# A change to a kernel

A Trainium2 kernel in raw Bass. Each change is traced through the code before it is run; then its result is given, and at the end why.

## The inputs

From the reference program:

~~~python
kernel_name = 'mk_gnn_resnorm_d2_gnn_r32_9b8321'
~~~

The reference program's inputs, by name, type and shape:

~~~text
x: float32 [3125, 128]
src: int32 [103125]
dst: int32 [103125]
edge_type_8: int32 [103125]
edge_weight: float32 [103125]
L0_gnn_conv_w: float32 [3, 128, 128]
L0_gnn_conv_b: float32 [3, 128]
L0_gnn_lin_w: float32 [128, 512]
L0_gnn_lin_b: float32 [128]
L1_gnn_bases: float32 [4, 128, 128]
L1_gnn_w_comp: float32 [8, 4]
~~~

## The kernel

This version passes the check below. Parts that the changes do not touch are left out, as marked.

~~~python
import concourse.bass as bass
from concourse import mybir
from contextlib import ExitStack
def build_program(nc, x, src, dst, etype, eweight, conv_w, conv_b, lin_w, lin_b, bases, w_comp, out):
    fp32, bf16 = mybir.dt.float32, mybir.dt.bfloat16
    i32, u32 = mybir.dt.int32, mybir.dt.uint32
    ALU = mybir.AluOpType
    ACT = mybir.ActivationFunctionType
    AX = mybir.AxisListType
    ds = bass.ds
    P = 128
    N, D = x.shape
    E = src.shape[0]
    LAYERS = conv_w.shape[0]
    RELS, NB = w_comp.shape
    BLK = 125
    NBLK = N // BLK
    ROWL = E // BLK
    TILES = -(-E // P)
    TPB = 33
    NCHK = -(-TILES // TPB)
    LTILES = TILES - TPB * (NCHK - 1)
    LNODES = N - P * (NCHK - 1)
    PADN = 4095
    assert N == NBLK * BLK and E == ROWL * BLK and 0 < LNODES <= P
    BW = 5
    QW = BW * NBLK
    WIN = 256
    WUSE = WIN - 1
    UB = 5
    NBUK = UB * P
    SSTEP = 165
    NSMP = E // SSTEP // BLK
    GRP = 4
    GN = GRP * BW
    NGRP = -(-(N // BW) // GRP)
    CH = 480
    GPC = CH // GN
    NCH = -(-N // CH)
    LASTG = NGRP - GPC * (NCH - 1)
    CW = [CH] * (NCH - 1) + [N - CH * (NCH - 1)]
    SW = [CH] * (NCH - 1) + [LASTG * GN]
    COFF = [CH * NBLK * c for c in range(NCH)]
    ADJ = COFF[-1] + NBLK * SW[-1]
    UBT = 4
    NUB = -(-NBLK // UBT)
    WN = 48
    WBACK = 21
    LO = [P * j // TPB - WBACK for j in range(TPB)]
    MAGIC = 12582912.0
    EPS = 1e-5
    BIG = 6 * P
    TURNS = [0] + [(GPC if c < NCH - 1 else LASTG) // GRP - 1 for c in range(1, NCH)]
    MOSTS = [sum(TURNS[0:c + 1]) for c in range(NCH)] + [sum(TURNS) + 1]
    TAILR = TILES - BIG
    LEFT = E - (TILES - 1) * P
    ctx = ExitStack()
    with ctx:
        def sb(name, shape, dt):
            return ctx.enter_context(nc.sbuf_tensor(name, shape, dt))
        def sem(name):
            return ctx.enter_context(nc.semaphore(name))
        arena = sb("arena", [P, ADJ], bf16)
        hT = sb("hT", [P, N], fp32)
        dinv_all = sb("dinv_all", [P, N], fp32)
        u = sb("u", [P, NBLK, 3, D], bf16)
        work = sb("work", [P, 3, UBT * D], fp32)
        wT = sb("wT", [P, LAYERS, D], fp32)
        linT = sb("linT", [P, LAYERS + 1, D], fp32)
        convb = sb("convb", [P, LAYERS], fp32)
        ident = sb("ident", [P, P], fp32)
        ones = sb("ones", [P, P], bf16)
        onesf = sb("onesf", [P, 1], fp32)
        dinv_col = sb("dinv_col", [P, NBLK], fp32)
        thr_g = sb("thr_g", [P, UB], fp32)
        idx_s = sb("idx_s", [P, UB], u32)
        idx_w = sb("idx_w", [P, UB], u32)
        pos = sb("pos", [P, 3, UB], fp32)
        deg = sb("deg", [P, UB, BW], fp32)
        flag = sb("flag", [P, 1], i32)
        epst = sb("epst", [P, 1], fp32)
        compB = sb("compB", [P, RELS * NB], fp32)
        adj = arena[:, ADJ // 2:ADJ].bitcast(mybir.dt.float8e5)
        adj_codes = arena[:, ADJ // 2:ADJ].bitcast(mybir.dt.uint8)
        CODE8 = 0x48
        def carve(byte, cols, dt, size):
            return arena[:, byte // 2:(byte + cols * size) // 2].bitcast(dt)
        dstP = carve(0, ROWL, i32, 4)
        thr = carve(3300 + 28, NBUK, fp32, 4)
        cmp = arena[:, 3200:3200 + UB * NBUK].rearrange("p (k g) -> p k g", k=UB)
        samp = carve(12800, 32, fp32, 4)
        swin = carve(13056, UB * SSTEP, i32, 4).rearrange("p (b e) -> p b e", b=UB)
        swinf = carve(16384, UB * SSTEP, fp32, 4).rearrange("p (b e) -> p b e", b=UB)
        EW = UB * WIN
        dwin = carve(20480, EW, i32, 4).rearrange("p (b e) -> p b e", b=UB)
        ewin = carve(25600, EW, i32, 4).rearrange("p (b e) -> p b e", b=UB)
        dwf = carve(30720, EW, fp32, 4).rearrange("p (b e) -> p b e", b=UB)
# ... lines 98 to 100 left out
        RAW = 7 * P
        raws = [carve(72000 + 3584 * a, RAW, dt, 4).rearrange("p (b e) -> p b e", b=7)
                for a, dt in enumerate((i32, i32, i32, fp32))]
        rawf = [carve(86400 + 3584 * a, RAW, fp32, 4).rearrange("p (b e) -> p b e", b=7) for a in range(3)] + [raws[3]]
        edgeT = [carve(97280 + 3328 * a, TILES, dt, 4) for a, dt in enumerate((fp32, u32, fp32, fp32))]
        baseT = carve(110720, TILES, fp32, 4)
        dlT = carve(114048, TILES, fp32, 4)
        inT = carve(117376, TILES, fp32, 4)
        wst = carve(121600, LAYERS * D, fp32, 4).rearrange("p (l d) -> p l d", l=LAYERS)
        lst = carve(123392, (LAYERS + 1) * D, fp32, 4)
        iota_f = carve(126976, P, fp32, 4)
        xst = carve(COFF[-1] * 2, NBLK * D, fp32, 4).rearrange("p (s d) -> p s d", s=NBLK)
        SLOTS = 4
        uflat = arena[:, 50304 // 2:(50304 + 7168 + 16384) // 2]
        sT = [uflat[:, 1280 * a:1280 * (a + 1)] for a in range(2)]
        identb = arena[:, 47616 // 2:47616 // 2 + P]
        totals = carve(47872, 4, fp32, 4)
        flagf = carve(47904, 4, fp32, 4)
        most = sb("most", [P, 40], fp32)
        largest = sb("largest", [P, 1], fp32)
        OHC = 2 * P * GRP * 2
        hot = [[uflat[:, 3584 + OHC * (2 * s + a):3584 + OHC * (2 * s + a + 1)].rearrange("p (j v t) -> p j v t", v=P, t=2)
                for a in range(2)] for s in range(SLOTS // 2)]
        iota_v = uflat[:, 2560:2560 + 2 * P].rearrange("p (v t) -> p v t", t=2)
        RB = CH * NBLK * 2
        h_old = [carve(RB * l, N, fp32, 4) for l in range(LAYERS)]
        basesS = carve(12544, NB * D, fp32, 4).rearrange("p (b d) -> p b d", b=NB)
        srcI = carve(14592, TILES, u32, 4)
        dl = carve(17920, TILES, fp32, 4)
        wE = carve(RB + 12544, TILES, fp32, 4)
        tyE = carve(RB + 15872, TILES, fp32, 4)
        linbB = carve(RB + 19200, D, fp32, 4)
        coef = carve(3 * RB, TILES * NB, fp32, 4).rearrange("p (t b) -> p t b", b=NB)
        relw = carve(3 * RB + 13312, TILES, fp32, 4)
        xb = carve(4 * RB, NBLK * D, fp32, 4).rearrange("p (s d) -> p s d", s=NBLK)
        acc = carve(4 * RB + 12800, NB * P, fp32, 4)
        carry = carve(4 * RB + 14848, NB * P, fp32, 4)
# ... lines 138 to 148 left out
        MS = 3
# ... lines 150 to 171 left out
        table_d = nc.dram_tensor("table_scratch", [N, D], fp32, kind="Internal").ap()
        dinv_d = nc.dram_tensor("dinv_scratch", [NBUK * BW], fp32, kind="Internal").ap()
        edge_d = [nc.dram_tensor(f"edge_scratch{a}", [P, TILES], dt, kind="Internal").ap()
                  for a, dt in enumerate((fp32, u32, fp32, fp32, fp32))]
        h_d = [nc.dram_tensor(f"h_scratch{l}", [P, N], fp32, kind="Internal").ap() for l in range(LAYERS)]
        x1_d = nc.dram_tensor("x1_scratch", [N, D], fp32, kind="Internal").ap()
        ps = ctx.enter_context(nc.psum_tensor("ps", [P, 8, 512], fp32))
# ... lines 179 to 183 left out
        s_const = sem("constants_made")
# ... lines 185 to 195 left out
        s_sq = sem("sqrt_ready")
        s_dinv = sem("dinv_ready")
        s_dinvd = sem("dinv_stored")
        s_dinvl = sem("dinv_columns_loaded")
        s_dinva = sem("dinv_rows_loaded")
        s_dl = sem("window_places_ready")
        s_edst = sem("edges_stored")
        s_tot = sem("totals_ready")
        s_totp = sem("totals_summed")
        s_hot = sem("onehots_ready")
        s_blk = sem("bucket_blocks_ready")
        s_adj = sem("adjacency_written")
        s_most = sem("largest_counts_known")
        s_w = sem("hw_ready")
        s_uf = sem("u_scaled")
        s_hi = sem("u_part0")
        s_r1 = sem("u_rest1")
        s_mid = sem("u_part1")
        s_u = sem("u_ready")
        s_agg = sem("aggregated")
        s_rd = sem("aggregate_read")
        s_exp = sem("exp_ready")
        s_h = sem("h_ready")
        s_hs = sem("h_stored")
        s_back = [sem(f"reloaded{r}") for r in range(6)]
# ... lines 221 to 243 left out
        s_ach = sem("act_chain")
# ... lines 245 to 270 left out
        GG = TPB // 3
        NJ = 2 + 8 + NCH + 6
        def cover(j):
            need = min(N, (j + 1) * UBT * BLK)
            return -(-need // CH)
        def blocks_of(j):
            return range(UBT * j, min(NBLK, UBT * (j + 1)))
        def agg_bank(l, c):
            return c % 3 if l == 0 else c % 5
        block = ctx.enter_context(nc.Block())
        GC = UBT * BLK
        GW = [min(N, GC * (c + 1)) - GC * c for c in range(NUB)]
        PASSES = 1 + LAYERS + NB
# ... lines 284 to 300 left out
        def general_pool(pool):
            pool.wait_ge(s_x1d, 16 * NUB)
            nc.gpsimd.iota(g_iota[:, :], pattern=[[1, N]], base=0, channel_multiplier=0, allow_small_or_imprecise_dtypes=True).then_inc(e_io, 1)
            nc.gpsimd.memset(g_rows[:, :], 1.0).then_inc(e_io, 1)
            nc.gpsimd.memset(g_zero[:, :], 0.0).then_inc(e_io, 1)
            nc.gpsimd.memset(g_nop[:, :], 0.0).then_inc(e_nop, 1)
            for p in range(1, PASSES):
                table = table_d if p <= LAYERS else x1_d
# ... lines 309 to 312 left out
                with pool.Fori(0, TILES) as t:
                    pool.wait_ge(e_idx, t + (TILES * (p - 1) + 1))
                    pool.wait_ge(e_nop, t + (TILES * (p - 1) + 1))
                    nc.gpsimd.tensor_tensor(g_nop[:, 0:1], epst[:, 0:1], epst[:, 0:1], ALU.add).then_inc(e_nop, 1)
                    nc.gpsimd.indirect_dma_start(out=g_rows[:, :], out_offset=None, in_=table,
                                                 in_offset=bass.IndirectOffsetOnAxis(ap=g_idx1[:, 0:1], axis=0)).then_inc(e_ga[p - 1], 16)
        def general_act(act):
            act.wait_ge(e_mm, TILES + 1)
            for c in range(NUB):
                ins = nc.scalar.activation(dinv_all[:, GC * c:GC * c + GW[c]], ps[:, c, 0:GW[c]], ACT.Sqrt, bias=onesf[:, 0:1])
                ins.then_inc(e_sq, 1)
            for l in range(LAYERS):
                for c in range(NUB):
                    act.wait_ge(e_min, NUB * l + c + 1)
                    nc.scalar.activation(work[:, 1, 0:GW[c]], work[:, 1, 0:GW[c]], ACT.Exp).then_inc(e_exp, 1)
            for r in range(2):
                act.wait_ge(e_var, r + 1)
                nc.scalar.activation(g_std[0:BLK, 0:NBLK], g_mv[0:BLK, :, 1], ACT.Sqrt, bias=epst[0:BLK, 0:1]).then_inc(e_std, 1)
        def general_dve(dve, link):
            V = nc.vector
# ... lines 333 to 342 left out
            def onehots(p):
                with dve.Fori(0, TILES) as t:
                    dve.wait_ge(e_mm, t + ((TILES + 1) * p + 1))
                    if p > 0:
                        V.tensor_copy(g_idx1[:, 0:1], g_src[:, ds(t, 1)]).then_inc(e_idx, 1)
                    if p <= LAYERS:
                        V.tensor_scalar(g_hot[:, :], g_iota[:, :], g_dst[:, ds(t, 1)], None, ALU.is_equal).then_inc(e_hot, 1)
                    else:
                        co = g_coef[:, ds(t, 1), p - 1 - LAYERS]
                        V.tensor_scalar(g_hot[:, :], g_iota[:, :], g_dst[:, ds(t, 1)], co, ALU.is_equal, ALU.mult).then_inc(e_hot, 1)
                dve.wait_ge(e_mm, (TILES + 1) * (p + 1))
            onehots(0)
# ... lines 355 to 357 left out
            for l in range(LAYERS):
                link(V.tensor_copy(g_h[l][:, :], hT[:, :]))
                V.tensor_tensor(g_hs[:, :], hT[:, :], dinv_all[:, :], ALU.mult).then_inc(e_hs, 1)
                for j in range(NUB):
                    b0, nb = blocks_of(j)[0], len(blocks_of(j))
# ... lines 363 to 367 left out
                for c in range(NUB):
# ... lines 369 to 371 left out
                    link(V.tensor_tensor(z, ps[:, c, 0:w], dinv_all[:, at:at + w], ALU.mult))
                    V.tensor_scalar(m, z, bias, 0.0, ALU.add, ALU.min).then_inc(e_min, 1)
                    link(V.tensor_scalar(z, z, bias, 0.0, ALU.add, ALU.max))
                    link(V.tensor_tensor(h, h, z, ALU.add))
# ... lines 376 to 379 left out
            def take(n, j, into):
                b0, nb = blocks_of(j)[0], len(blocks_of(j))
                dve.wait_ge(e_lin, NUB * n + j + 1)
                o = into[0:BLK, b0:b0 + nb, :]
                V.tensor_tensor(o, ps[0:BLK, 7, 0:nb * D].rearrange("p (s d) -> p s d", d=D), o, ALU.add).then_inc(e_lc, 1)
            def norm(r, v):
                for s in range(NBLK):
                    link(V.bn_stats(g_bn[0:BLK, 0:6], v[0:BLK, s, :]))
                    ins = V.bn_aggr(g_mv[0:BLK, s, :], g_bn[0:BLK, 0:6])
                    ins.then_inc(e_var, 1) if s == NBLK - 1 else link(ins)
                dve.wait_ge(e_std, r + 1)
                link(V.reciprocal(g_std[0:BLK, 0:NBLK], g_std[0:BLK, 0:NBLK]))
                for s in range(NBLK):
                    ins = V.tensor_scalar(v[0:BLK, s, :], v[0:BLK, s, :], g_mv[0:BLK, s, 0:1], g_std[0:BLK, s:s + 1], ALU.subtract, ALU.mult)
                    ins.then_inc((e_x1, e_y)[r], 1) if s == NBLK - 1 else link(ins)
            for j in range(NUB):
                take(0, j, g_xb)
# ... lines 397 to 410 left out
        def general_pe(pe):
            T = nc.tensor
            pe.wait_ge(e_io, 3)
            pe.wait_ge(e_ld, 16 * 8)
            def tiles(p):
                with pe.Fori(0, TILES) as t:
                    if p > 0:
                        pe.wait_ge(e_ga[p - 1], t * 16 + 16)
                    pe.wait_ge(e_hot, t + (TILES * p + 1))
                    for c in range(NUB):
                        last = T.matmul(ps[:, c, 0:GW[c]], g_rows[:, :], g_hot[:, GC * c:GC * c + GW[c]],
                                        start=False, stop=False, skip_group_check=True)
                    last.then_inc(e_mm, 1)
            def clear():
                for c in range(NUB):
                    last = T.matmul(ps[:, c, 0:GW[c]], g_zero[:, :], g_iota[:, 0:GW[c]],
                                    start=True, stop=False, skip_group_check=True)
                last.then_inc(e_mm, 1)
# ... lines 429 to 467 left out
        def _(sp):
# ... lines 469 to 513 left out
            FULL = P * (NCHK - 1)
# ... lines 515 to 517 left out
            with sp.If(covered == 1):
# ... lines 519 to 521 left out
                with sp.Fori(0, NCHK - 1) as c:
                    sp.wait_ge(s_y, c + 1)
                    sp.dma_start(out_v[ds(c, 1), :, :].rearrange("s p d -> (s p) d"), ystage[:, 0, :]).then_inc(s_out, 16)
                sp.wait_ge(s_y, NCHK)
                sp.dma_start(out[FULL:N, :], ystage[0:LNODES, 0, :]).then_inc(s_out, 16)
                sp.wait_ge(s_out, 16 * NCHK)
            with sp.Else():
                general_sp(sp)
        @block.gpsimd
        def _(pool):
            for a in range(4):
                nc.gpsimd.memset(raws[a][:, 6, :], PADN if a == 0 else 0).then_inc(s_pad, 1)
            nc.gpsimd.iota(thr[:, :], pattern=[[BW, NBUK]], base=0, channel_multiplier=0, allow_small_or_imprecise_dtypes=True).then_inc(s_iota, 1)
            nc.gpsimd.iota(thr_g[:, :], pattern=[[BW * P, UB]], base=0, channel_multiplier=BW, allow_small_or_imprecise_dtypes=True).then_inc(s_iota, 1)
            nc.gpsimd.iota(iota_f[:, :], pattern=[[1, P]], base=0, channel_multiplier=-1, allow_small_or_imprecise_dtypes=True).then_inc(s_iota, 1)
            nc.gpsimd.iota(iota_v[:, :, :], pattern=[[1, P], [0, 2]], base=0, channel_multiplier=0, allow_small_or_imprecise_dtypes=True).then_inc(s_iota, 1)
            nc.gpsimd.iota(baseT[:, :], pattern=[[P, TILES]], base=0, channel_multiplier=0, allow_small_or_imprecise_dtypes=True).then_inc(s_iota, 1)
            nc.gpsimd.memset(ones[:, :], 1.0).then_inc(s_const, 1)
            nc.gpsimd.memset(onesf[:, :], 1.0).then_inc(s_const, 1)
            nc.gpsimd.memset(epst[:, :], EPS).then_inc(s_const, 1)
            nc.gpsimd.memset(dwin[:, :, WUSE:WIN], 0).then_inc(s_const, 1)
            nc.gpsimd.memset(ewin[:, :, WUSE:WIN], 0).then_inc(s_const, 1)
            edges_of = [a.rearrange("(n o) -> n o", o=1) for a in (dst, src)]
            pool.wait_ge(s_idxs, 1)
            for b in range(UB):
                nc.gpsimd.indirect_dma_start(out=swin[:, b, :], out_offset=None, in_=edges_of[0],
                                             in_offset=bass.IndirectOffsetOnAxis(ap=idx_s[:, b:b + 1], axis=0)).then_inc(s_swin, 16)
            pool.wait_ge(s_idxw, 1)
            for b in range(UB):
                for a, win in enumerate((dwin, ewin)):
                    nc.gpsimd.indirect_dma_start(out=win[:, b, 0:WUSE], out_offset=None, in_=edges_of[a],
                                                 in_offset=bass.IndirectOffsetOnAxis(ap=idx_w[:, b:b + 1], axis=0)).then_inc(s_bwin, 16)
            for t in range(NUB + 1):
                if t < NUB:
                    b0, nb = blocks_of(t)[0], len(blocks_of(t))
                    pool.wait_ge(s_hi, t + 1)
                    wk = work[0:BLK, t % 3, 0:nb * D].rearrange("p (s d) -> p s d", d=D)
                    nc.gpsimd.tensor_tensor(wk, wk, u[0:BLK, b0:b0 + nb, 0, :], ALU.subtract).then_inc(s_r1, 1)
                if t >= 1:
                    b0, nb = blocks_of(t - 1)[0], len(blocks_of(t - 1))
                    pool.wait_ge(s_mid, t)
                    wk = work[0:BLK, (t - 1) % 3, 0:nb * D].rearrange("p (s d) -> p s d", d=D)
                    nc.gpsimd.tensor_tensor(u[0:BLK, b0:b0 + nb, 2, :], wk, u[0:BLK, b0:b0 + nb, 1, :], ALU.subtract).then_inc(s_u, 1)
            pool.wait_ge(s_agg, NCH * (LAYERS - 1) + 5)
            nc.gpsimd.iota(iota_w[:, :], pattern=[[1, WN]], base=0, channel_multiplier=0, allow_small_or_imprecise_dtypes=True).then_inc(s_zero, 1)
            nc.gpsimd.memset(carry[:, :], 0.0).then_inc(s_zero, 1)
            pool.wait_ge(s_agg, NCH * (LAYERS - 1) + 6)
            nc.gpsimd.memset(zeros[:, :], 0.0).then_inc(s_zero, 1)
            pool.wait_ge(s_flag, 1)
            covered = pool.value_load(flag[0:1, 0:1], min_val=0, max_val=1)
            with pool.If(covered == 1):
                def gathers(c, first, count=TPB):
                    for g in range(-(-count // GG)):
                        pool.wait_ge(s_idx, 3 * c + g + 1)
                        if not first:
                            pool.wait_ge(s_mu, TPB * c - TPB + GG * (g + 1))
                        pool.wait_ge(s_x1d, 16 * NUB)
                        if not first or g:
                            pool.wait_ge(s_pch, c * 3 + g)
                        nc.gpsimd.tensor_tensor(fst[:, 12:13], epst[:, 0:1], epst[:, 0:1], ALU.add).then_inc(s_pch, 1)
                        for j in range(GG * g, min(count, GG * (g + 1))):
                            nc.gpsimd.indirect_dma_start(out=gat[:, j, :], out_offset=None, in_=x1_d,
                                                         in_offset=bass.IndirectOffsetOnAxis(ap=idxg[:, j:j + 1], axis=0)).then_inc(s_g[g], 16)
                gathers(0, True)
                with pool.Fori(1, NCHK - 1) as c:
                    gathers(c, False)
                gathers(NCHK - 1, False, count=LTILES)
            with pool.Else():
                general_pool(pool)
        @block.scalar
        def _(act):
            for a in range(3):
                act.wait_ge(s_raw[a], 48)
                nc.scalar.copy(rawf[a][:, 0:6, :], raws[a][:, 0:6, :]).then_inc(s_rawf, 1)
                nc.scalar.copy(rawf[a][0:TAILR, 6, :], raws[a][0:TAILR, 6, :]).then_inc(s_rawf, 1)
            n = 0
            def take(dest, rows, cols):
                nonlocal n
                act.wait_ge(s_job, n + 1)
                nc.scalar.copy(dest, ps[0:rows, n % 7, 0:cols]).then_inc(s_ev, 1)
                n += 1
            take(wT[:, :, :].rearrange("p l d -> p (l d)"), P, LAYERS * D)
# ... lines 604 to 607 left out
            for c in range(NCH):
                w = min(N, 500 * (c + 1)) - 500 * c
                take(hT[:, 500 * c:500 * c + w], P, w)
            act.wait_ge(s_deg, 1)
            nc.scalar.activation(deg[:, :, :], deg[:, :, :], ACT.Sqrt, bias=onesf[:, 0:1]).then_inc(s_sq, 1)
            for a in range(2):
                for q in range(3):
                    nb = min(2, UB - 2 * q)
                    o = sT[a].rearrange("p (b g h) -> p b h g", b=UB, h=2)[:, 2 * q:2 * q + nb, :, :]
                    act.wait_ge(s_job, n + 1)
                    for bb in range(nb):
                        ins = nc.scalar.copy(o[:, bb, :, :], ps[:, n % 7, 256 * bb:256 * bb + 256].rearrange("p (h g) -> p h g", h=2))
                        if bb == nb - 1:
                            ins.then_inc(s_ev, 1)
                        else:
                            ins.then_inc(s_ach, 1)
                    n += 1
            act.wait_ge(s_edst, 80)
            act.wait_ge(s_tot, 2)
            act.wait_ge(s_ev, NJ)
            def write_block(c, i, slot):
                region = adj[:, COFF[c]:COFF[c] + NBLK * SW[c]].rearrange("p (s n) -> p s n", s=NBLK)
                k = GPC * c + 2 * i + slot
                act.wait_ge(s_blk, k + 1)
                at = i * (2 * GN) + slot * GN
                nc.scalar.copy(region[:, :, at:at + GN], ps[:, 3 + k % SLOTS, 0:GN * NBLK].rearrange("p (n s) -> p s n", s=NBLK), saturate=False).then_inc(s_adj, 1)
            def parts(l, t):
                if t < NUB:
                    b0, nb = blocks_of(t)[0], len(blocks_of(t))
                    act.wait_ge(s_uf, NUB * l + t + 1)
                    nc.scalar.copy(u[0:BLK, b0:b0 + nb, 0, :], work[0:BLK, t % 3, 0:nb * D].rearrange("p (s d) -> p s d", d=D)).then_inc(s_hi, 1)
                if 0 < t <= NUB:
                    b0, nb = blocks_of(t - 1)[0], len(blocks_of(t - 1))
                    act.wait_ge(s_r1, NUB * l + t)
                    nc.scalar.copy(u[0:BLK, b0:b0 + nb, 1, :], work[0:BLK, (t - 1) % 3, 0:nb * D].rearrange("p (s d) -> p s d", d=D)).then_inc(s_mid, 1)
            def exps(l, c):
                act.wait_ge(s_rd, 2 * NCH * l + 2 * c + 2)
                nc.scalar.activation(work[:, 1, 0:CW[c]], work[:, 1, 0:CW[c]], ACT.Exp).then_inc(s_exp, 1)
            for i in range(GPC // 2):
                for slot in range(2):
                    write_block(0, i, slot)
# ... lines 649 to 666 left out
            for j in range(NUB):
                b0, nb = blocks_of(j)[0], len(blocks_of(j))
                act.wait_ge(s_var, j + 1)
                nc.scalar.activation(rstd[0:BLK, b0:b0 + nb], mv[0:BLK, b0:b0 + nb, 1], ACT.Sqrt, bias=epst[0:BLK, 0:1]).then_inc(s_std, 1)
            act.wait_ge(s_flag, 1)
            covered = act.value_load(flag[0:1, 0:1], min_val=0, max_val=1)
            with act.If(covered == 1):
                act.wait_ge(s_zero, 3)
                nc.scalar.copy(ps[:, 4, 0:WN], iota_w[:, :]).then_inc(s_iw, 1)
                with act.Fori(0, NCHK) as c:
                    act.wait_ge(s_fv, c + 1)
                    nc.scalar.activation(fst[:, 8:9], fst[:, 7:8], ACT.Sqrt, bias=epst[:, 0:1]).then_inc(s_fs, 1)
            with act.Else():
                general_act(act)
        @block.vector
        def _(dve):
            chain = [0]
            def link(ins):
                chain[0] = chain[0] + 1
                ins.then_inc(s_vch, 1)
                dve.wait_ge(s_vch, chain[0])
            def rolled(lo, hi, links, body):
                start = chain[0]
                with dve.Fori(lo, hi) as i:
                    chain[0] = (i - lo) * links + start
                    body(i)
                chain[0] = start + links * (hi - lo)
            V = nc.vector
# ... lines 695 to 704 left out
            V.tensor_copy(idx_s[:, :], pos[:, 0, :]).then_inc(s_idxs, 1)
            link(V.tensor_scalar(baseT[:, :], baseT[:, :], 0.5, 1.0 / TPB, ALU.add, ALU.mult))
            link(V.tensor_scalar(baseT[:, :], baseT[:, :], -0.5, MAGIC, ALU.add, ALU.add))
            link(V.tensor_scalar(baseT[:, :], baseT[:, :], MAGIC, float(WBACK), ALU.subtract, ALU.subtract))
            dve.wait_ge(s_swin, 16 * UB)
            link(V.tensor_copy(swinf[:, :, :], swin[:, :, :]))
            for b in range(UB):
                link(V.tensor_scalar(junk[:, 0:SSTEP], swinf[:, b, :], thr_g[:, b:b + 1], None, ALU.is_lt, ALU.add, accum_out=pos[:, 1, b:b + 1]))
            link(V.tensor_tensor(pos[:, 2, :], pos[:, 0, :], pos[:, 1, :], ALU.add))
            link(V.tensor_scalar(pos[:, 2, :], pos[:, 2, :], float(E - WUSE), None, ALU.min))
            V.tensor_copy(idx_w[:, :], pos[:, 2, :]).then_inc(s_idxw, 1)
            dve.wait_ge(s_ev, 10)
            link(V.tensor_tensor(dlT[:, :], edgeT[0][:, :], baseT[:, :], ALU.subtract))
            link(V.memset(totals[:, :], 0.0))
            link(V.tensor_scalar(inT[:, :], dlT[:, :], 0.0, None, ALU.is_ge))
            V.scalar_tensor_tensor(baseT[:, :], dlT[:, :], float(WN), inT[:, :], ALU.is_lt, ALU.mult,
                                   accum_out=totals[:, 1:2]).then_inc(s_dl, 1)
            dve.wait_ge(s_const, 5)
            dve.wait_ge(s_bwin, 32 * UB)
            link(V.tensor_copy(swf[:, :, :], ewin[:, :, :]))
            link(V.tensor_copy(dwf[:, :, :], dwin[:, :, :]))
            link(V.tensor_scalar(hif[:, :, :], swf[:, :, :], 0.5, 1.0 / BLK, ALU.add, ALU.mult))
            link(V.tensor_scalar(hif[:, :, :], hif[:, :, :], -0.5, MAGIC, ALU.add, ALU.add))
            link(V.tensor_scalar(hif[:, :, :], hif[:, :, :], MAGIC, None, ALU.subtract))
            V.scalar_tensor_tensor(swf[:, :, :], hif[:, :, :], float(-BLK), swf[:, :, :], ALU.mult, ALU.add).then_inc(s_win, 1)
            for b in range(UB):
                link(V.tensor_scalar(dwf[:, b, :], dwf[:, b, :], thr_g[:, b:b + 1], None, ALU.subtract))
            link(V.memset(dwf[:, :, WUSE:WIN], -1.0))
            V.scalar_tensor_tensor(hif[:, :, :], dwf[:, :, :], float(NBLK), hif[:, :, :], ALU.mult, ALU.add).then_inc(s_win, 1)
            for b in range(UB):
                for k in range(BW):
                    link(V.tensor_scalar(junk[:, 0:WIN], dwf[:, b, :], float(k), None, ALU.is_equal, ALU.add, accum_out=deg[:, b, k:k + 1]))
            link(V.memset(totals[:, 2:4], 0.0))
            V.tensor_reduce(totals[:, 0:1], deg[:, :, :], AX.XY, ALU.add).then_inc(s_tot, 1)
            dve.wait_ge(s_tot, 1)
            V.memset(flagf[:, :], 0.0).then_inc(s_deg, 1)
            dve.wait_ge(s_sq, 1)
            V.reciprocal(deg[:, :, :], deg[:, :, :]).then_inc(s_dinv, 1)
            dve.wait_ge(s_ev, NJ)
            dve.wait_ge(s_win, 2)
            V.tensor_copy(flagf[:, 0:1], totals[:, 0:1]).then_inc(s_tot, 1)
            BANK0 = [0, 1, 2, 7, 0, 1, 2]
            def onehots(k, pair, first, groups=2):
                if not first:
                    dve.wait_ge(s_blk, k - (SLOTS - 2))
                for a in range(2):
                    w = (P, QW)[a]
                    codes = sT[a][:, ds(k * 8, 8 * groups)].rearrange("p (j t) -> p j t", t=2)
                    V.tensor_tensor(hot[pair][a][:, 0:GRP * groups, 0:w, :], iota_v[:, None, 0:w, :].broadcast_to([P, GRP * groups, w, 2]),
                                    codes[:, :, None, :].broadcast_to([P, GRP * groups, w, 2]), ALU.is_equal).then_inc(s_hot, 1)
            def scaled(l, t):
                b0, nb = blocks_of(t)[0], len(blocks_of(t))
                dve.wait_ge(s_w, NUB * l + t + 1)
                if t >= 3:
                    dve.wait_ge(s_u, NUB * l + t - 2)
                bank = BANK0[t] if l == 0 else 5 + t % 3
                wk = work[0:BLK, t % 3, 0:nb * D].rearrange("p (s d) -> p s d", d=D)
                V.tensor_tensor(wk, ps[0:BLK, bank, 0:nb * D].rearrange("p (s d) -> p s d", d=D),
                                dinv_col[0:BLK, b0:b0 + nb, None].broadcast_to([BLK, nb, D]), ALU.mult).then_inc(s_uf, 1)
            def parts(l):
                for t in range(NUB + 2):
                    if t < NUB:
                        scaled(l, t)
                    if 1 <= t <= NUB:
                        q = t - 1
                        b0, nb = blocks_of(q)[0], len(blocks_of(q))
                        dve.wait_ge(s_hi, NUB * l + q + 1)
                        wk = work[0:BLK, q % 3, 0:nb * D].rearrange("p (s d) -> p s d", d=D)
                        V.tensor_tensor(wk, wk, u[0:BLK, b0:b0 + nb, 0, :], ALU.subtract).then_inc(s_r1, 1)
                    if t >= 2:
                        q = t - 2
                        b0, nb = blocks_of(q)[0], len(blocks_of(q))
                        dve.wait_ge(s_mid, NUB * l + q + 1)
                        wk = work[0:BLK, q % 3, 0:nb * D].rearrange("p (s d) -> p s d", d=D)
                        V.tensor_tensor(u[0:BLK, b0:b0 + nb, 2, :], wk, u[0:BLK, b0:b0 + nb, 1, :], ALU.subtract).then_inc(s_u, 1)
                dve.wait_ge(s_u, NUB * l + NUB)
            def post(l, c):
                w, at = CW[c], CH * c
                z, m = work[:, 0, 0:w], work[:, 1, 0:w]
                h = hT[:, at:at + w]
                b = convb[:, ds(l, 1)]
                dve.wait_ge(s_agg, NCH * l + c + 1)
                V.tensor_tensor(z, ps[:, agg_bank(l, c), 0:w], dinv_all[:, at:at + w], ALU.mult).then_inc(s_rd, 1)
                dve.wait_ge(s_rd, 2 * NCH * l + 2 * c + 1)
                V.tensor_scalar(m, z, b, 0.0, ALU.add, ALU.min).then_inc(s_rd, 1)
                dve.wait_ge(s_rd, 2 * NCH * l + 2 * c + 2)
                link(V.tensor_scalar(z, z, b, 0.0, ALU.add, ALU.max))
                link(V.tensor_tensor(h, h, z, ALU.add))
                dve.wait_ge(s_exp, NCH * l + c + 1)
                V.scalar_tensor_tensor(h, m, -1.0, h, ALU.add, ALU.add).then_inc(s_h, 1)
                dve.wait_ge(s_h, NCH * l + c + 1)
            for i in range(GPC // 2):
                onehots(2 * i, i % 2, i < 2)
                if i == 1:
                    dve.wait_ge(s_dinvl, 16)
                if 1 <= i <= NUB:
                    scaled(0, i - 1)
            dve.wait_ge(s_u, NUB)
            for c in range(1, NCH):
                for pair in range(2):
                    onehots(GPC * c + 2 * pair, pair, False)
                if c == 2:
                    dve.wait_ge(s_hs, 16)
                    dve.wait_ge(s_dinva, 16)
                if c >= 2:
                    post(0, c - 2)
                turns = TURNS[c]
                piece = NBLK * CH // turns
                with dve.Fori(1, turns + 1) as i:
                    for pair in range(2):
                        onehots(i * SLOTS + (GPC * c + 2 * pair), pair, False)
                    dve.wait_ge(s_adj, GPC * c)
                    V.tensor_reduce(most[:, ds(i + (MOSTS[c - 1] - 1), 1)], adj_codes[:, ds(i * piece + (COFF[c - 1] - piece), piece)],
                                    AX.X, ALU.max).then_inc(s_most, 1)
            onehots(NGRP - 1, 0, False, groups=1)
            for c in (NCH - 2, NCH - 1):
                post(0, c)
            parts(1)
            dve.wait_ge(s_hs, 32)
            for c in range(NCH):
                if c == 0:
                    V.tensor_reduce(most[:, MOSTS[NCH - 1]:MOSTS[NCH - 1] + 1], adj_codes[:, COFF[NCH - 1]:ADJ], AX.X, ALU.max).then_inc(s_most, 1)
                post(1, c)
            L = LAYERS - 1
            parts(L)
            dve.wait_ge(s_hs, 16 * LAYERS)
            def relation(r):
                link(V.scalar_tensor_tensor(relw[:, :], tyE[:, :], float(r), wE[:, :], ALU.is_equal, ALU.mult))
                for b in range(NB):
                    s = compB[:, r * NB + b:r * NB + b + 1]
                    if r == 0:
                        link(V.tensor_scalar(coef[:, :, b], relw[:, :], s, None, ALU.mult))
                    else:
                        link(V.scalar_tensor_tensor(coef[:, :, b], relw[:, :], s, coef[:, :, b], ALU.mult, ALU.add))
            done = 0
            for c in range(NCH):
                if c == NCH - 1:
                    dve.wait_ge(s_back[4], 16)
                    link(V.tensor_tensor(xb[0:BLK], xb[0:BLK], linbB[0:BLK, None, :].broadcast_to([BLK, NBLK, D]), ALU.add))
                post(L, c)
                if c == 1:
                    dve.wait_ge(s_back[1], 64)
                for _ in range((0, 2, 2, 2, 1, 1, 0)[c]):
                    relation(done)
                    done += 1
            dve.wait_ge(s_most, MOSTS[-1])
            link(V.tensor_reduce(largest[:, :], most[:, 0:MOSTS[-1]], AX.X, ALU.max))
            V.tensor_scalar(totals[:, 2:3], largest[:, :], float(CODE8), float(E) / P, ALU.is_lt, ALU.mult).then_inc(s_tot, 1)
            dve.wait_ge(s_totp, 1)
            link(V.tensor_scalar(flagf[0:1, 0:3], ps[0:1, 7, 0:3], float(E), None, ALU.is_equal))
            link(V.tensor_tensor(flagf[0:1, 0:1], flagf[0:1, 0:1], flagf[0:1, 1:2], ALU.mult))
            link(V.tensor_tensor(flagf[0:1, 0:1], flagf[0:1, 0:1], flagf[0:1, 2:3], ALU.mult))
            V.tensor_copy(flag[0:1, 0:1], flagf[0:1, 0:1]).then_inc(s_flag, 1)
            for t in range(NUB + 1):
                if t < NUB:
                    b0, nb = blocks_of(t)[0], len(blocks_of(t))
                    dve.wait_ge(s_lin, t + 1)
                    y = xb[0:BLK, b0:b0 + nb, :]
                    link(V.tensor_tensor(y, ps[0:BLK, 5 + t % 3, 0:nb * D].rearrange("p (s d) -> p s d", d=D), y, ALU.add))
                    for q in range(nb):
                        link(V.bn_stats(bnst[0:BLK, q, 0:6], xb[0:BLK, b0 + q, :]))
                    for q in range(nb):
                        ins = V.bn_aggr(mv[0:BLK, b0 + q, :], bnst[0:BLK, q, 0:6])
                        ins.then_inc(s_var, 1) if q == nb - 1 else link(ins)
                    dve.wait_ge(s_var, t + 1)
                if t > 0:
# ... lines 871 to 873 left out
                    for q in range(b0, b0 + nb):
                        ins = V.tensor_scalar(xb[0:BLK, q, :], xb[0:BLK, q, :], mv[0:BLK, q, 0:1], rstd[0:BLK, q:q + 1], ALU.subtract, ALU.mult)
                        ins.then_inc(s_x1, 1) if q == b0 + nb - 1 else link(ins)
            dve.wait_ge(s_x1, NUB)
            dve.wait_ge(s_back[0], 64)
# ... lines 879 to 881 left out
            with dve.If(covered == 1):
                def indices(c, g, count=TPB):
                    w = min(count, GG * (g + 1)) - GG * g
                    V.tensor_copy(idxg[:, GG * g:GG * g + w], srcI[:, ds(c * TPB + GG * g, w)]).then_inc(s_idx, 1)
                for g in range(3):
                    indices(0, g)
                dve.wait_ge(s_iw, 1)
                dve.wait_ge(s_x1r, 32)
                def moving(c, j, first):
                    if not first:
                        dve.wait_ge(s_mu, c * TPB + (j - MS + 1))
                    V.scalar_tensor_tensor(mov[:, j % MS, :, :], ps[:, 4:5, 0:WN].broadcast_to([P, NB, WN]),
                                           dl[:, ds(c * TPB + j, 1)],
                                           coef[:, ds(c * TPB + j, 1), :].rearrange("p t b -> p (t b)")[:, :, None].broadcast_to([P, NB, WN]),
                                           ALU.is_equal, ALU.mult).then_inc(s_m, 1)
                def fold(c, count=TPB):
                    dve.wait_ge(s_mu, c * TPB + count)
                    link(V.tensor_tensor(acc[:, :], ps[:, 0, 0:NB * P], carry[:, :], ALU.add))
                    V.tensor_copy(carry[:, :], ps[:, 1, 0:NB * P]).then_inc(s_fold, 1)
                    dve.wait_ge(s_fold, c + 1)
                def stats(c):
                    dve.wait_ge(s_fin, c + 1)
                    yv = ystage[:, 1, :]
                    link(V.tensor_tensor(yv, ps[:, 3, 0:D], x1r[:, ds(c, 1), :].rearrange("p s d -> p (s d)"), ALU.add))
                    link(V.bn_stats(fst[:, 0:6], yv))
                    V.memset(fst[:, 10:11], 0.0)
                    V.bn_aggr(fst[:, 6:8], fst[:, 0:6]).then_inc(s_fv, 1)
                def norm(c, first):
                    dve.wait_ge(s_fs, c + 1)
                    link(V.reciprocal(fst[:, 9:10], fst[:, 8:9]))
                    if not first:
                        dve.wait_ge(s_out, c * 16)
                    V.tensor_scalar(ystage[:, 0, :], ystage[:, 1, :], fst[:, 6:7], fst[:, 9:10], ALU.subtract, ALU.mult).then_inc(s_y, 1)
                    dve.wait_ge(s_y, c + 1)
                def chunk(c, head, second=False, count=TPB, following=TPB):
                    at_stats, at_norm = (17, 21) if count == TPB else (11, 13)
                    for j in range(count):
# ... lines 919 to 932 left out
                chunk(0, True)
                chunk(1, False, second=True)
                rolled(2, NCHK - 2, 4, lambda c: chunk(c, False))
                chunk(NCHK - 2, False, following=LTILES)
                chunk(NCHK - 1, False, count=LTILES, following=0)
                fold(NCHK - 1, LTILES)
                V.tensor_copy(aggf[:, :, :].rearrange("p b n -> p (b n)"), acc[:, :]).then_inc(s_af, 1)
                stats(NCHK - 1)
                norm(NCHK - 1, False)
            with dve.Else():
                chain[0] = before
                general_dve(dve, link)
        @block.tensor
        def _(pe):
            T = nc.tensor
            pe.wait_ge(s_const, 5)
            pe.wait_ge(s_cmp, NSMP)
            for b in range(UB):
                for k in range(NSMP):
                    last = T.matmul(ps[:, 7, b:b + 1], cmp[0:BLK, k, P * b:P * (b + 1)], ones[0:BLK, 0:1], start=(k == 0), stop=(k == NSMP - 1))
            last.then_inc(s_cnt, 1)
            n = 0
            def job(parts):
                nonlocal n
                if n >= 7:
                    pe.wait_ge(s_ev, n - 6)
                for o0, o1, src_ap, rows in parts:
                    last = T.transpose(ps[0:src_ap.shape[1], n % 7, o0:o1], src_ap, ident[0:rows, 0:rows])
                last.then_inc(s_job, 1)
                n += 1
# ... lines 963 to 981 left out
            pe.wait_ge(s_ev, NJ)
            pe.wait_ge(s_tot, 2)
            BANK0 = [0, 1, 2, 7, 0, 1, 2]
            def products(l, j):
                bank = BANK0[j] if l == 0 else 5 + j % 3
                for q, s in enumerate(blocks_of(j)):
                    last = T.matmul(ps[0:BLK, bank, D * q:D * (q + 1)], hT[:, BLK * s:BLK * (s + 1)],
                                    wT[:, l, :], start=True, stop=True)
                last.then_inc(s_w, 1)
            def build(k, slot, first, c=None, q0=0, count=0):
                pe.wait_ge(s_hot, k // 2 * 2 + 2)
                if not first:
                    pe.wait_ge(s_adj, k - (SLOTS - 1))
                done = 0
                for at in range(2 * GRP):
# ... lines 997 to 1001 left out
                    while done < count * (at + 1) // (2 * GRP):
                        one_row(0, c, q0 + done // 3, done % 3, first=(q0 == 0))
                        done += 1
            def one_row(l, c, s, k, first=False, end=False):
                region = adj[0:BLK, COFF[c]:COFF[c] + NBLK * SW[c]].rearrange("p (s n) -> p s n", s=NBLK)
                return T.matmul(ps[:, agg_bank(l, c), 0:CW[c]], u[0:BLK, s, k, :], region[:, s, 0:CW[c]],
                                start=(first and s == 0 and k == 0), stop=(end and k == 2))
            def rows(l, c, s, first=False, end=False):
                for k in range(3):
                    last = one_row(l, c, s, k, first, end)
                return last
            def own_loops(l, c):
                lo, end = CH * c, CH * c + CW[c]
                while lo < end:
                    s = lo // BLK
                    hi = min(end, BLK * (s + 1))
                    for k in range(3):
                        T.matmul(ps[:, agg_bank(l, c), lo - CH * c:hi - CH * c], u[0:BLK, s, k, :], identb[0:BLK, lo - BLK * s:hi - BLK * s],
                                 start=False, stop=False)
                    lo = hi
# ... lines 1022 to 1029 left out
            for c in range(1, NCH):
# ... lines 1031 to 1034 left out
                if c == 1:
                    pe.wait_ge(s_u, NUB)
                pe.wait_ge(s_adj, GPC * c)
                if c - 1 >= 3:
                    pe.wait_ge(s_rd, 2 * (c - 1 - 3) + 1)
# ... lines 1040 to 1047 left out
                rows(0, c - 1, NBLK - 1, end=True).then_inc(s_agg, 1)
            pe.wait_ge(s_adj, NGRP)
            pe.wait_ge(s_rd, 2 * (NCH - 1 - 3) + 1)
            for s in range(NBLK - 1):
# ... lines 1052 to 1054 left out
            for l in range(1, LAYERS):
# ... lines 1056 to 1060 left out
                for c in range(NCH):
# ... lines 1062 to 1070 left out
                    rows(l, c, NBLK - 1, end=True).then_inc(s_agg, 1)
            pe.wait_ge(s_tot, 3)
            pe.wait_ge(s_dl, 1)
            T.matmul(ps[0:1, 7, 0:3], onesf[:, 0:1], totals[:, 0:3], start=True, stop=True).then_inc(s_totp, 1)
            pe.wait_ge(s_flag, 1)
            for r in range(3):
# ... lines 1077 to 1089 left out
            with pe.If(covered == 1):
                pe.wait_ge(s_zero, 3)
                pe.wait_ge(s_x1, NUB)
                NPREV = sum(1 for j in range(TPB) if LO[j] < 0)
                def tile(c, j, count):
                    if j % GG == 0:
                        pe.wait_ge(s_g[j // GG], c * (16 * GG) + 16 * min(GG, count - j))
                    pe.wait_ge(s_m, c * TPB + (j + 1))
                    cuts = [(2, LO[j], min(0, LO[j] + WN)), (0, max(0, LO[j]), min(P, LO[j] + WN)), (1, max(P, LO[j]), LO[j] + WN)]
                    off = {0: 0, 1: -P, 2: P}
                    for bank, a, b in cuts:
                        if a >= b:
                            continue
                        o = ps[:, bank, 0:NB * P].rearrange("p (b n) -> p b n", b=NB)[:, :, a + off[bank]:b + off[bank]]
                        last = T.matmul(o, gat[:, j, :], mov[:, j % MS, :, a - LO[j]:b - LO[j]], start=False, stop=False, skip_group_check=True)
                    last.then_inc(s_mu, 1)
                def finish(c):
                    pe.wait_ge(s_af, c + 1)
                    for b in range(NB):
                        last = T.matmul(ps[:, 3, 0:D], aggf[:, b, :], basesS[:, b, :], start=(b == 0), stop=(b == NB - 1))
                    last.then_inc(s_fin, 1)
                def chunk(c, head, count=TPB):
                    if not head:
                        pe.wait_ge(s_fold, c)
                    for bank in (2, 0, 1):
                        T.matmul(ps[:, bank, 0:NB * P], zeros[:, 0:P], zeros[:, 0:NB * P], start=True, stop=False, skip_group_check=True)
                    for j in range(count):
                        tile(c, j, count)
                        if j == min(12, count - 5) and not head:
                            finish(c - 1)
# ... lines 1120 to 1126 left out
_INS = ['x', 'src', 'dst', 'edge_type_8', 'edge_weight', 'L0_gnn_conv_w', 'L0_gnn_conv_b', 'L0_gnn_lin_w',
        'L0_gnn_lin_b', 'L1_gnn_bases', 'L1_gnn_w_comp']
_OUTS = [((3125, 128), 'float32')]
def kernel(**inputs):
# ... lines 1131 to 1136 left out
    for name in _INS:
        a = _np.ascontiguousarray(inputs[name])
        arrays[f"in_{name}_dram"] = a
        args.append(nc.dram_tensor(f"in_{name}_dram", a.shape, _mybir.dt.from_np(a.dtype), kind="ExternalInput").ap())
    for i, (shape, dtype) in enumerate(_OUTS):
        dt = _mybir.dt.from_np(_np.dtype(dtype))
        args.append(nc.dram_tensor(f"out_{i}_dram", shape, dt, kind="ExternalOutput").ap())
# ... lines 1144 to 1148 left out
~~~

## The check

Each version is built for the chip and then run in the instruction-level simulator with its race detector on. The run must end, and the outputs must be finite and agree with the reference within bounds. A version can fail by a data race, a semaphore race, a deadlock, NaN or inf, wrong values, a read of memory that it has not written, or a refusal by the build. The simulator fills memory that was never written with NaN and refuses most reads of bytes that still belong to an earlier tile.

## Change 1, to the kernel above

~~~diff
--- before.py
+++ after.py
@@ -50,8 +50,6 @@
     MAGIC = 12582912.0
     EPS = 1e-5
     BIG = 6 * P
-    TURNS = [0] + [(GPC if c < NCH - 1 else LASTG) // GRP - 1 for c in range(1, NCH)]
-    MOSTS = [sum(TURNS[0:c + 1]) for c in range(NCH)] + [sum(TURNS) + 1]
     TAILR = TILES - BIG
     LEFT = E - (TILES - 1) * P
     ctx = ExitStack()
@@ -81,8 +79,6 @@
         epst = sb("epst", [P, 1], fp32)
         compB = sb("compB", [P, RELS * NB], fp32)
         adj = arena[:, ADJ // 2:ADJ].bitcast(mybir.dt.float8e5)
-        adj_codes = arena[:, ADJ // 2:ADJ].bitcast(mybir.dt.uint8)
-        CODE8 = 0x48
         def carve(byte, cols, dt, size):
             return arena[:, byte // 2:(byte + cols * size) // 2].bitcast(dt)
         dstP = carve(0, ROWL, i32, 4)
@@ -116,12 +112,14 @@
         identb = arena[:, 47616 // 2:47616 // 2 + P]
         totals = carve(47872, 4, fp32, 4)
         flagf = carve(47904, 4, fp32, 4)
-        most = sb("most", [P, 40], fp32)
-        largest = sb("largest", [P, 1], fp32)
+        excess = sb("excess", [P, 1], fp32)
+        minus7 = sb("minus7", [P, 1], fp32)
         OHC = 2 * P * GRP * 2
         hot = [[uflat[:, 3584 + OHC * (2 * s + a):3584 + OHC * (2 * s + a + 1)].rearrange("p (j v t) -> p j v t", v=P, t=2)
                 for a in range(2)] for s in range(SLOTS // 2)]
         iota_v = uflat[:, 2560:2560 + 2 * P].rearrange("p (v t) -> p v t", t=2)
+        over = uflat[:, 2560 + 2 * P:2560 + 2 * P + 2 * NGRP].bitcast(fp32)
+        above = [arena[:, 74000 // 2 + 500 * s:74000 // 2 + 500 * (s + 1)] for s in range(SLOTS)]
         RB = CH * NBLK * 2
         h_old = [carve(RB * l, N, fp32, 4) for l in range(LAYERS)]
         basesS = carve(12544, NB * D, fp32, 4).rearrange("p (b d) -> p b d", b=NB)
@@ -205,7 +203,6 @@
         s_hot = sem("onehots_ready")
         s_blk = sem("bucket_blocks_ready")
         s_adj = sem("adjacency_written")
-        s_most = sem("largest_counts_known")
         s_w = sem("hw_ready")
         s_uf = sem("u_scaled")
         s_hi = sem("u_part0")
@@ -539,6 +536,7 @@
             nc.gpsimd.memset(ones[:, :], 1.0).then_inc(s_const, 1)
             nc.gpsimd.memset(onesf[:, :], 1.0).then_inc(s_const, 1)
             nc.gpsimd.memset(epst[:, :], EPS).then_inc(s_const, 1)
+            nc.gpsimd.memset(minus7[:, :], -7.0).then_inc(s_const, 1)
             nc.gpsimd.memset(dwin[:, :, WUSE:WIN], 0).then_inc(s_const, 1)
             nc.gpsimd.memset(ewin[:, :, WUSE:WIN], 0).then_inc(s_const, 1)
             edges_of = [a.rearrange("(n o) -> n o", o=1) for a in (dst, src)]
@@ -624,13 +622,16 @@
                     n += 1
             act.wait_ge(s_edst, 80)
             act.wait_ge(s_tot, 2)
+            act.wait_ge(s_const, 6)
             act.wait_ge(s_ev, NJ)
             def write_block(c, i, slot):
                 region = adj[:, COFF[c]:COFF[c] + NBLK * SW[c]].rearrange("p (s n) -> p s n", s=NBLK)
                 k = GPC * c + 2 * i + slot
                 act.wait_ge(s_blk, k + 1)
                 at = i * (2 * GN) + slot * GN
-                nc.scalar.copy(region[:, :, at:at + GN], ps[:, 3 + k % SLOTS, 0:GN * NBLK].rearrange("p (n s) -> p s n", s=NBLK), saturate=False).then_inc(s_adj, 1)
+                nc.scalar.copy(region[:, :, at:at + GN], ps[:, 3 + k % SLOTS, 0:GN * NBLK].rearrange("p (n s) -> p s n", s=NBLK), saturate=False).then_inc(s_ach, 1)
+                counts = ps[:, 3 + k % SLOTS, 0:GN * NBLK]
+                nc.scalar.activation(above[k % SLOTS], counts, ACT.Relu, bias=minus7[:, 0:1], accum_out=over[:, k:k + 1]).then_inc(s_adj, 1)
             def parts(l, t):
                 if t < NUB:
                     b0, nb = blocks_of(t)[0], len(blocks_of(t))
@@ -719,7 +720,7 @@
             link(V.tensor_scalar(inT[:, :], dlT[:, :], 0.0, None, ALU.is_ge))
             V.scalar_tensor_tensor(baseT[:, :], dlT[:, :], float(WN), inT[:, :], ALU.is_lt, ALU.mult,
                                    accum_out=totals[:, 1:2]).then_inc(s_dl, 1)
-            dve.wait_ge(s_const, 5)
+            dve.wait_ge(s_const, 6)
             dve.wait_ge(s_bwin, 32 * UB)
             link(V.tensor_copy(swf[:, :, :], ewin[:, :, :]))
             link(V.tensor_copy(dwf[:, :, :], dwin[:, :, :]))
@@ -808,22 +809,17 @@
                     dve.wait_ge(s_dinva, 16)
                 if c >= 2:
                     post(0, c - 2)
-                turns = TURNS[c]
-                piece = NBLK * CH // turns
-                with dve.Fori(1, turns + 1) as i:
+                with dve.Fori(1, (GPC if c < NCH - 1 else LASTG) // SLOTS) as i:
                     for pair in range(2):
                         onehots(i * SLOTS + (GPC * c + 2 * pair), pair, False)
-                    dve.wait_ge(s_adj, GPC * c)
-                    V.tensor_reduce(most[:, ds(i + (MOSTS[c - 1] - 1), 1)], adj_codes[:, ds(i * piece + (COFF[c - 1] - piece), piece)],
-                                    AX.X, ALU.max).then_inc(s_most, 1)
             onehots(NGRP - 1, 0, False, groups=1)
             for c in (NCH - 2, NCH - 1):
                 post(0, c)
             parts(1)
+            dve.wait_ge(s_adj, NGRP)
+            link(V.tensor_reduce(excess[:, :], over[:, :], AX.X, ALU.max))
             dve.wait_ge(s_hs, 32)
             for c in range(NCH):
-                if c == 0:
-                    V.tensor_reduce(most[:, MOSTS[NCH - 1]:MOSTS[NCH - 1] + 1], adj_codes[:, COFF[NCH - 1]:ADJ], AX.X, ALU.max).then_inc(s_most, 1)
                 post(1, c)
             L = LAYERS - 1
             parts(L)
@@ -847,9 +843,7 @@
                 for _ in range((0, 2, 2, 2, 1, 1, 0)[c]):
                     relation(done)
                     done += 1
-            dve.wait_ge(s_most, MOSTS[-1])
-            link(V.tensor_reduce(largest[:, :], most[:, 0:MOSTS[-1]], AX.X, ALU.max))
-            V.tensor_scalar(totals[:, 2:3], largest[:, :], float(CODE8), float(E) / P, ALU.is_lt, ALU.mult).then_inc(s_tot, 1)
+            V.tensor_scalar(totals[:, 2:3], excess[:, :], 0.0, float(E) / P, ALU.is_equal, ALU.mult).then_inc(s_tot, 1)
             dve.wait_ge(s_totp, 1)
             link(V.tensor_scalar(flagf[0:1, 0:3], ps[0:1, 7, 0:3], float(E), None, ALU.is_equal))
             link(V.tensor_tensor(flagf[0:1, 0:1], flagf[0:1, 0:1], flagf[0:1, 1:2], ALU.mult))
@@ -945,7 +939,7 @@
         @block.tensor
         def _(pe):
             T = nc.tensor
-            pe.wait_ge(s_const, 5)
+            pe.wait_ge(s_const, 6)
             pe.wait_ge(s_cmp, NSMP)
             for b in range(UB):
                 for k in range(NSMP):
~~~

### Trace

1. The diff, hunk by hunk.
 - `TURNS` and `MOSTS` go; `adj_codes` and `CODE8` go.
 - `most` and `largest` become `excess` and `minus7` (both [P,1] fp32). `over` (in `uflat`) and `above` (four arena slices) are new.
 - Semaphore `s_most` goes. Pool gains a memset of `minus7` on `s_const`.
 - ScalarE waits `s_const` 6. `write_block` now issues a copy (on `s_ach`), then a Relu with `accum_out=over[:, k:k+1]` (on `s_adj`).
 - VectorE and TensorE waits on `s_const` go from 5 to 6.
 - The VectorE loop loses its `s_adj` wait and its reduce, and has a new bound. A reduce of `over` follows `parts(1)`, and the layer-1 reduce goes.
 - The final test becomes `excess == 0`.

2. Sizes. `N` is 3125, so NBLK = 25, QW = 125, GN = 20, NGRP = ceil(625/4) = 157, GPC = 24, NCH = 7 and LASTG = 13. ADJ = 72000 + 25*260 = 78500 bf16 columns, so the arena is 157000 bytes and `adj` starts at byte 78500. `dstP` ends at 3300 if ROWL = 825; this fits NSMP = 5, E = 103125 and TILES = 806. `wst` has room for three layers (1536 of 1792 bytes).

3. Place of `over`. `uflat` starts at byte 50304. `sT` takes elements 0..2559, `iota_v` 2560..2815, `over` 2816..3129 (157 fp32), and `hot` starts at 3584. In bytes `over` is 55936..56563, a multiple of 4. No live neighbour in `uflat` is touched.

4. Place of `above`. Bytes 74000 + 1000s for s = 0..3 end at 78000, below `adj` at 78500. `hot` ends at element 3584 + 4*2048 = 11776, byte 73856, below 74000. Are the bytes still in use by `raws`? `raws[0]` is 72000..75583 and `raws[1]` 75584..79167. Their printed readers are the ScalarE copies into `rawf`, which come first on the same queue. The Trainium skill's page on the memory of matmul sums gives the ScalarE queue as strict FIFO, and `act.wait_ge(s_ev, NJ)` plus `s_edst` 80 stand between, after the transposes of the results. That place is clear on the printed lines.

5. Later tenants. `coef` starts at 3*24000 = 72000 and covers `above`, but `relation` writes it in layer 2, after VectorE has waited `s_adj` 157. `h_old[2]` covers 48000..60499, which contains `over`. Could its reload land before `over` is read? Its contents are the h stored for layer 2, which needs VectorE's layer-1 `post` results, issued after `link(V.tensor_reduce(excess...))`. A reload of that store follows the read by data. The sp lines themselves are left out, as are the carves at 98 to 100 and 138 to 148; nothing is guessed there.

6. `s_adj` moved off the copy. Does a consumer of `adj` that waits `s_adj` know the copy landed? The copy now raises only `s_ach`, and the Relu behind it raises `s_adj`. Both are on ScalarE, whose queue the skill calls strict FIFO. The `sT` code relies on the same relation: all but the last copy of a group raise `s_ach`, and VectorE reads `sT` after `s_ev` alone. The count stays one per block, 157 in all. No printed wait is on `s_ach`.

7. PSUM slot reuse. Block k uses bank 3 + k % 4. TensorE's `build` waits `s_adj` k-3. For k = 4 that is 1: both reads of block 0 are over. For k = 80 it is 77, so block 76 is done; for k = 156 it is 153, block 152. The increment on the second reader protects the bank longer than before, so neither read meets the next write.

8. Reuse of `above[k % 4]`. The previous writer is block k-4. ScalarE waits `s_blk` k+1, given after `build` waited `s_adj` k-3, which includes the Relu of k-4. Writes to one slot are ordered through that round trip, not only by the queue.

9. Operands of the Relu. Input [P, 500] fp32 in one bank (2000 bytes), output [P, 500] bf16 in SBUF, bias a [P,1] fp32 pointer, accumulator output [P,1] fp32 in SBUF: all legal for ScalarE. `accum_out` is not seeded by any memset; the engine sums along the free dim and writes its accumulator, and each column is used by one block. Is `k` an integer? `at:at + GN` and the bank index are plain slices of the same variables and the printed loop is a Python range; the other call sites lie in left-out lines.

10. `s_const`. Pool raises it for `ones`, `onesf`, `epst`, `minus7`, `dwin`, `ewin`: six. The three printed waits ask for 6, so `ewin` is included before `swf` is made, and `minus7` before the first Relu.

11. The VectorE loop. Old: TURNS = 24//4 - 1 = 5, `Fori(1, 6)`. New: `Fori(1, 24 // 4)` = `Fori(1, 6)`. Last chunk old: 13//4 - 1 = 2, `Fori(1, 3)`; new `Fori(1, 3)`. Groups 144..151, then 152..155, and group 156 by the single call: the trips match. Removed with it is `dve.wait_ge(s_adj, GPC * c)`. Who leaned on it? `onehots` waits `s_blk` k-2 for its `hot` slots, `scaled` waits `s_w` and `s_u`, `post` waits `s_agg`. This reduce and the layer-1 one, which goes too, were the only readers of `adj_codes`, so nothing else loses its order.

12. Reading `over`. `dve.wait_ge(s_adj, NGRP)` requires all 157 Relus, so columns 0..156 are written. TensorE already needed `s_adj` 157 to finish layer 0, whose posts precede this on VectorE, so the wait cannot hang. `link` adds one increment and one wait to the chain at build time, consistent with `rolled`. `excess` is complete before the later `tensor_scalar`.

13. Meaning. Code 0x48 in e5m2 is 2^3 = 8, so the old test is count < 8 after rounding. The new sum of max(count - 7, 0) is 0 exactly when all integer counts are at most 7, and positive terms cannot cancel. The result is E/P = 103125/128, exact in fp32, and the sum over 128 partitions is 103125, as `flagf` tests. Rows and columns are the same ones the copy covered.

14. Remaining. `s_tot` still gets its third increment there. SBUF shrinks: 164 bytes of `most` and `largest` give way to 8, or fewer columns after any padding.

15. Weighing. No step ends in a failure. The riskiest access is `adj` read by TensorE under an increment now carried by the Relu; ScalarE's FIFO, used already for `sT`, closes it. Slot reuse of `above` is closed by `pe.wait_ge(s_adj, k - (SLOTS - 1))`. Left-out carves and call sites remain the residual doubt. The forecast is a pass.

Verdict before the run: it passes the check (chance of passing: 84 in 100).

### Result

The version passed the check. It also gave the right result on a Trainium2 chip.

## Why change 1 passed

A near version was refused by the build:

~~~text
AssertionError: ran out of SBUF while allocating tensor over (dt.float32[128, 157]); need 628B, have 416B (base=228928, top=229344)
  line 1137, in kernel: build_program(nc, *args)
  line 115, in build_program: over = sb("over", [P, NGRP], fp32)
  line 58, in sb: return ctx.enter_context(nc.sbuf_tensor(name, shape, dt))
~~~

From that version to this one:

~~~diff
--- before.py
+++ after.py
@@ -113,5 +113,4 @@
         totals = carve(47872, 4, fp32, 4)
         flagf = carve(47904, 4, fp32, 4)
-        over = sb("over", [P, NGRP], fp32)
         excess = sb("excess", [P, 1], fp32)
         minus7 = sb("minus7", [P, 1], fp32)
@@ -120,4 +119,6 @@
                 for a in range(2)] for s in range(SLOTS // 2)]
         iota_v = uflat[:, 2560:2560 + 2 * P].rearrange("p (v t) -> p v t", t=2)
+        over = uflat[:, 2560 + 2 * P:2560 + 2 * P + 2 * NGRP].bitcast(fp32)
+        above = [arena[:, 74000 // 2 + 500 * s:74000 // 2 + 500 * (s + 1)] for s in range(SLOTS)]
         RB = CH * NBLK * 2
         h_old = [carve(RB * l, N, fp32, 4) for l in range(LAYERS)]
@@ -631,5 +632,5 @@
                 nc.scalar.copy(region[:, :, at:at + GN], ps[:, 3 + k % SLOTS, 0:GN * NBLK].rearrange("p (n s) -> p s n", s=NBLK), saturate=False).then_inc(s_ach, 1)
                 counts = ps[:, 3 + k % SLOTS, 0:GN * NBLK]
-                nc.scalar.activation(counts, counts, ACT.Relu, bias=minus7[:, 0:1], accum_out=over[:, k:k + 1]).then_inc(s_adj, 1)
+                nc.scalar.activation(above[k % SLOTS], counts, ACT.Relu, bias=minus7[:, 0:1], accum_out=over[:, k:k + 1]).then_inc(s_adj, 1)
             def parts(l, t):
                 if t < NUB:
@@ -816,4 +817,6 @@
                 post(0, c)
             parts(1)
+            dve.wait_ge(s_adj, NGRP)
+            link(V.tensor_reduce(excess[:, :], over[:, :], AX.X, ALU.max))
             dve.wait_ge(s_hs, 32)
             for c in range(NCH):
@@ -841,6 +844,4 @@
                     relation(done)
                     done += 1
-            dve.wait_ge(s_adj, NGRP)
-            link(V.tensor_reduce(excess[:, :], over[:, :], AX.X, ALU.max))
             V.tensor_scalar(totals[:, 2:3], excess[:, :], 0.0, float(E) / P, ALU.is_equal, ALU.mult).then_inc(s_tot, 1)
             dve.wait_ge(s_totp, 1)
~~~

The version holds because the new 628-byte array takes no new SBUF. `over = uflat[:, 2560 + 2 * P:2560 + 2 * P + 2 * NGRP].bitcast(fp32)` lies in arena bytes 55936 to 56563, between `iota_v`, which ends at element 2816, and `hot`, which starts at 3584.

The near version asked for `over = sb("over", [P, NGRP], fp32)`. The message gives the rule: 157 fp32 columns need 628B per partition and 416B were left, so the build stopped at that line. Removing `most` (160 bytes of data) did not free enough.

A place inside the arena is borrowed, and the read was moved earlier too; the lines that reload `h_old` are left out, so whether the later read would have clashed is not shown. `h_old[2]` covers bytes 48000 to 60499 and would overlay `over`. The near version reduced `over` only after the `relation` calls of the last layer; this version does it after `parts(1)`, behind `dve.wait_ge(s_adj, NGRP)`, before the layer-1 `post` calls.

`above` likewise occupies bytes 74000 to 77999, under `adj` at 78500 and over the later `coef`. The near version wrote the Relu back onto `counts` in PSUM; that form was never reached in a run, so its behaviour is not run.

The trace in hindsight. The forecast was right. Steps 3 and 5 decided it: the bytes of `over`, and its read before the layer-2 tenant. Step 14 is consistent with the near version's refusal, since the array is carved and not allocated.

Step 6's relation holds on the printed lines: for ScalarE's copies into `sT` VectorE waits on `s_ev` and not on `s_ach`, and the `dve.wait_ge(s_win, 2)` that follows `dve.wait_ge(s_ev, NJ)` is on increments that VectorE raises itself.

Steps 4, 5 and 9 rested partly on left-out carves, reloads and call sites. The pass settles the doubt over clashes there for the check, and the right result on the chip agrees.

To carry over. When a change places a new array inside a shared arena because a separate allocation does not fit, add up its bytes against each neighbour and later tenant, and check that its last read comes before the next tenant's write.
